# A change to a kernel

A Trainium2 kernel in raw Bass. Each change is traced through the code before it is run; then its result is given, and at the end why.

## The kernel

This version passes the check below. Parts that the changes do not touch are left out, as marked.

~~~python
import numpy as np
def program(nc, ins, out_t):
    import contextlib
    import concourse.bass as bass
    from concourse import mybir
    F32, I32, BF16 = mybir.dt.float32, mybir.dt.int32, mybir.dt.bfloat16
    ALU, ACT, AX = mybir.AluOpType, mybir.ActivationFunctionType, mybir.AxisListType
    NB, T, C = ins["x"].shape
    P = 128
    NT = T // P
    NTT = NB * NT
    H = ins["FkT"].shape[1]
    HC = H // P
    CHUNKS = (0, 2, 1, 3)
    E = ins["routerT"].shape[1]
    F = ins["gateT"].shape[1]
    FC = F // P
    NBLK = NTT + E - 1
    ROW = 2 * C + 4
    NUM = 2 * C
    ROOM = NB * T + P
    PADS = E * ROOM
    SPARE = NBLK - NTT
    LAG = 3
    DEPTH = 6
    EPS, KMAX = 1e-5, 60.0
    HALF = C // 2
    ctx = contextlib.ExitStack()
    with ctx:
        def sb(name, shape, dt=F32):
            return ctx.enter_context(nc.sbuf_tensor(name, shape, dt))
        ident = sb("ident", [P, P])
        ones_bf = sb("ones_bf", [P, P], BF16)
        before_bf = sb("before_bf", [P, P], BF16)
        vecs = sb("vecs", [P, 10])
        derived = sb("derived", [P, 12])
        modc = sb("modc", [P, 6, NB])
# ... lines 38 to 45 left out
        Wr = sb("Wr", [P, C])
        Wo = sb("Wo", [P, C])
        Fk = sb("Fk", [P, H])
        Fv = sb("Fv", [P, HC, C])
        Fr = sb("Fr", [P, C])
        Wg = sb("Wg", [P, F])
        Wu = sb("Wu", [P, F])
        Wd = sb("Wd", [P, FC, C])
        router = sb("router", [P, E])
        h2_all = sb("h2_all", [P, NB * T])
        x3_rows = sb("x3_rows", [P, NB, T])
        gb_rows = sb("gb_rows", [P, NB, C])
        Wd_gb = sb("Wd_gb", [P, 2, FC, C])
        rows = sb("rows", [P, NTT, ROW])
        top = sb("top", [P, NTT])
        slot_i = sb("slot_i", [P, NTT], I32)
        hot = sb("hot", [P, 2, NT * E], BF16)
        seen = sb("seen", [P, 2, E], BF16)
        room_bf = sb("room_bf", [P, E], BF16)
        cand = sb("cand", [P, NT * E])
        best = sb("best", [P, NT])
        slot_f = sb("slot_f", [P, NT])
        hotsum = sb("hotsum", [P, E])
        iota_e = sb("iota_e", [P, NT * E])
        room = sb("room", [P, E])
# ... lines 71 to 79 left out
        table = sb("table", [P, 2], I32)
        up_experts = sb("up_experts", [P, E, 2 * F])
        down_experts = sb("down_experts", [P, FC, E, C])
        WORK = 27 * (T + 8)
        work = sb("work", [P, WORK])
        at = [0]
        def carve(n):
            a = at[0]
            at[0] += n
            assert at[0] <= WORK, (at[0], WORK)
            return work[:, a:a + n]
        def flat(t):
            return t.rearrange("p j c -> p (j c)")
        def tiles(ap):
            return ap.rearrange("p (j c) -> p j c", c=C)
        xtok, ht = tiles(carve(T)), tiles(carve(T))
# ... lines 96 to 99 left out
        n3t, n4t = carve(T), carve(T)
        relus = [carve(T) for _ in range(HC)]
        h2w, x3w = carve(T), carve(T)
        stat = [carve(3 * NT).rearrange("p (j s) -> p j s", s=3) for _ in range(4)]
        rstd = [carve(NT) for _ in range(4)]
        shift = [carve(NT) for _ in range(4)]
        eexp = carve(NT)
        neghalf = sb("neghalf", [P, NT])
        one = sb("one", [P, 1])
        at[0] = 0
        sg = [[carve(T) for _ in range(FC)] for _ in range(2)]
        xb = [carve(ROW) for _ in range(DEPTH)]
        xbT = [carve(P) for _ in range(2)]
        sge = [carve(F) for _ in range(2)]
        acte = [carve(F) for _ in range(2)]
        aT = [carve(F) for _ in range(2)]
        yb = [carve(C) for _ in range(DEPTH)]
        number = [carve(1).bitcast(I32) for _ in range(DEPTH)]
        pad_row = sb("pad_row", [P, NUM])
        pad_id = sb("pad_id", [P, SPARE + E, ROW - NUM])
        bank = [ctx.enter_context(nc.psum_tensor(f"bank{n}", [P, 512], F32)) for n in range(8)]
        bR, bK, bV, bT2, bX2, bT3, bFK, bFK2 = range(8)
        bFV, bLG, bT1, bFR, bT4, bRT = bR, bK, bV, bT2, bX2, bT3
        shared_banks = ((bT1, bFR, bFK, bFK2), (bR, bK, bX2, bT3))
        def tok(n):
            return bank[n][:].rearrange("p (j c) -> p j c", c=C)
        sorted_rows = nc.dram_tensor("sorted_rows", [PADS + (SPARE + E) * P, ROW], F32, kind="Internal").ap()
        class Signal:
            def __init__(self, name, per, unit=1):
                self.sem = ctx.enter_context(nc.semaphore(name))
                self.per, self.unit = per, unit
            def after(self, i, part=None):
                return (i * self.per + (self.per if part is None else part)) * self.unit
        L_small = Signal("L_small", 2, 16)
        L_wmod = Signal("L_wmod", 1, 16)
        L_att = Signal("L_att", 5, 16)
        L_ffn = Signal("L_ffn", 3, 16)
        L_shared = Signal("L_shared", 4, 16)
        L_experts = Signal("L_experts", 3, 16)
        L_pads = Signal("L_pads", 2 + E, 16)
        K_pool = Signal("K_pool", 16)
        K_dve = Signal("K_dve", 32)
        K_act = Signal("K_act", 5)
        K_pe = Signal("K_pe", 1 + NB // 2)
        K_rows = Signal("K_rows", NB)
        K_gbm = Signal("K_gbm", 2)
        K_gb = Signal("K_gb", 2)
        L_gb = Signal("L_gb", NT, 16)
        A_x = Signal("A_x", 1, 16)
        A_xT = Signal("A_xT", 1, 16)
        A_st = [Signal(f"A_st{n}", NT // 2) for n in range(4)]
        A_rs = [Signal(f"A_rs{n}", 4) for n in range(4)]
# ... lines 152 to 187 left out
        B_hot = Signal("B_hot", 4)
        B_seen = Signal("B_seen", 2)
        B_rank = Signal("B_rank", 1)
        B_slot = Signal("B_slot", 3)
        B_table = Signal("B_table", 13)
        B_out = Signal("B_out", NT, 16)
        C_gu = Signal("C_gu", 2 * FC)
        C_sg = Signal("C_sg", FC)
        C_act = Signal("C_act", FC)
        C_dn = Signal("C_dn", 1)
        C_scale = Signal("C_scale", 1)
        C_base = Signal("C_base", 1)
        C_out = Signal("C_out", 1, 16)
        D_x = [Signal(f"D_x{q}", 1, 16) for q in range(DEPTH)]
        D_t = Signal("D_t", 1)
        D_xT = Signal("D_xT", 1)
        D_gu = Signal("D_gu", 1)
        D_sg = Signal("D_sg", 1)
        D_act = Signal("D_act", 1)
        D_at = Signal("D_at", 1)
        D_aT = Signal("D_aT", 1)
        D_dn = Signal("D_dn", 1)
        D_y = Signal("D_y", 2)
        D_out = [Signal(f"D_out{q}", 1, 16) for q in range(DEPTH)]
        g1, b1, g2, b2, tm1, cm1, tdec, tfirst, tm2, cm2 = (vecs[:, n:n + 1] for n in range(10))
        tg1, tb1, tg2, tb2, mA1, mA2, ed, eu, e_td, om1, om2, _ = (derived[:, n:n + 1] for n in range(12))
        SA, CA, GA, SB_, CB, GB = range(6)
        wmod = up_experts[:, 0:2, :].rearrange("p a b -> p (a b)")[:, 0:6 * C]
        scb = h2_all[:].rearrange("p (b c) -> p b c", c=T)[:, :, 0:P]
        def batch(n):
            return 0 <= n < NB
        def block_no(n):
            return 0 <= n < NBLK
        def span(b, n):
            return slice(b * n, (b + 1) * n)
        block = ctx.enter_context(nc.Block())
        @block.sync
        def _(sp):
            def tokens(t, b):
                return t[b].rearrange("(j p) c -> p j c", p=P)
            def load_x(b):
                if b:
                    sp.wait_ge(A_n1.sem, A_n1.after(b - 1))
                sp.dma_start(xtok, tokens(ins["x"], b)).then_inc(A_x.sem, 16)
            def load_xT(b):
                if b:
                    sp.wait_ge(A_x3.sem, A_x3.after(b - 1))
                sp.dma_start(xT, ins["xT"][:, span(b, T)]).then_inc(A_xT.sem, 16)
            def base_out(b):
                sp.wait_ge(C_base.sem, C_base.after(b))
                sp.dma_start(tokens(out_t[0:NB * T].rearrange("(b t) c -> b t c", b=NB), b), tiles(x3_rows[:, b])).then_inc(C_out.sem, 16)
            sp.dma_start(cT[:], ins["cT"]).then_inc(L_small.sem, 16)
            sp.dma_start(vecs[:], ins["vecs"]).then_inc(L_small.sem, 16)
            sp.dma_start(wmod, ins["wmod"]).then_inc(L_wmod.sem, 16)
            load_x(0)
            sp.dma_start(Wk[:], ins["WkT"]).then_inc(L_att.sem, 16)
            sp.dma_start(Wv[:], ins["WvT"]).then_inc(L_att.sem, 16)
            sp.dma_start(Wr[:], ins["WrT"]).then_inc(L_att.sem, 16)
            sp.dma_start(Wo[:], ins["WoT"]).then_inc(L_att.sem, 16)
            sp.dma_start(router[:], ins["routerT"]).then_inc(L_att.sem, 16)
            sp.dma_start(Fk[:], ins["FkT"]).then_inc(L_ffn.sem, 16)
            sp.dma_start(Fv[:], ins["FvT"].rearrange("(k p) c -> p k c", p=P)).then_inc(L_ffn.sem, 16)
            sp.dma_start(Fr[:], ins["FrT"]).then_inc(L_ffn.sem, 16)
            load_xT(0)
            load_x(1)
            sp.dma_start(Wg[:], ins["gateT"]).then_inc(L_shared.sem, 16)
            sp.dma_start(Wu[:], ins["upT"]).then_inc(L_shared.sem, 16)
            sp.dma_start(Wd[:], ins["downT"].rearrange("(k p) c -> p k c", p=P)).then_inc(L_shared.sem, 16)
            sp.dma_start(down_experts[:, 0], ins["down"][:, 0:P, :].rearrange("e p c -> p e c")).then_inc(L_shared.sem, 16)
            sp.dma_start(down_experts[:, 1], ins["down"][:, P:2 * P, :].rearrange("e p c -> p e c")).then_inc(L_experts.sem, 16)
            load_x(2)
            sp.wait_ge(K_rows.sem, K_rows.after(0))
            sp.dma_start(up_experts[:, 0:E // 2, :], ins["gate_up"][0:E // 2].rearrange("e p f -> p e f")).then_inc(L_experts.sem, 16)
            sp.dma_start(up_experts[:, E // 2:, :], ins["gate_up"][E // 2:].rearrange("e p f -> p e f")).then_inc(L_experts.sem, 16)
            sp.wait_ge(K_gb.sem, K_gb.after(0))
            for j in range(NT):
                sp.dma_start(rows[:].rearrange("p (b j) r -> p b j r", j=NT)[:, :, j, C:2 * C], gb_rows[:]).then_inc(L_gb.sem, 16)
            for s in range(LAG, NB):
                load_x(s)
                load_xT(s - LAG + 1)
            sp.wait_ge(K_pool.sem, K_pool.after(0))
            pads = sorted_rows[PADS:, :].rearrange("(k p) r -> p k r", p=P)
            sp.dma_start(pads[:, :, 0:NUM], pad_row[:].rearrange("p (o r) -> p o r", o=1).broadcast_to([P, SPARE + E, NUM])).then_inc(L_pads.sem, 16)
            sp.dma_start(pads[:, :, NUM:], pad_id[:]).then_inc(L_pads.sem, 16)
            for b in range(NB - LAG + 1, NB):
                load_xT(b)
            for b in range(NB // 2):
                base_out(b)
            sp.wait_ge(L_pads.sem, L_pads.after(0, 2))
            sp.wait_ge(B_table.sem, B_table.after(0, 1))
            for e in range(E):
                at_row = nc.s_assert_within(sp.value_load(pad_at[0:1, e:e + 1]), e * ROOM, (e + 1) * ROOM - P,
                                            skip_runtime_bounds_check_because="a count is at most NB * T")
                sp.dma_start(sorted_rows[bass.ds(at_row, P), :], sorted_rows[PADS + (SPARE + e) * P:PADS + (SPARE + e + 1) * P, :]).then_inc(L_pads.sem, 16)
            for b in range(NB // 2, NB):
                base_out(b)
            sp.wait_ge(B_table.sem, B_table.after(0))
            sp.wait_ge(L_pads.sem, L_pads.after(0))
            sp.wait_ge(B_out.sem, B_out.after(NB - 1))
            for j in range(NBLK):
                q, i = j % DEPTH, j // DEPTH
                at_row = nc.s_assert_within(sp.value_load(table[j:j + 1, 1:2]), 0, PADS + (SPARE - 1) * P,
                                            skip_runtime_bounds_check_because="the table makes it as min(row, last)")
                if i:
                    sp.wait_ge(D_y.sem, D_y.after(j - DEPTH))
                sp.dma_start(xb[q], sorted_rows[bass.ds(at_row, P), :]).then_inc(D_x[q].sem, 16)
            for q in range(DEPTH):
                sp.wait_ge(D_out[q].sem, D_out[q].after((NBLK - 1 - q) // DEPTH))
        @block.gpsimd
        def _(pool):
            K = K_pool.sem
            pool.memset(one[:], 1.0).then_inc(K, 1)
            pool.memset(ident[:], 0.0).then_inc(K, 1)
            pool.memset(neghalf[:], -0.5).then_inc(K, 1)
            pool.wait_ge(K, 3)
            pool.affine_select(out=ident[:], in_=ident[:], compare_op=ALU.not_equal, fill=1.0, base=0,
                               pattern=[[-1, P]], channel_multiplier=1).then_inc(K, 1)
            pool.memset(ones_bf[:], 1.0).then_inc(K, 1)
            pool.wait_ge(K, 5)
            pool.affine_select(out=before_bf[:], in_=ones_bf[:], compare_op=ALU.is_gt, fill=0.0, base=0,
                               pattern=[[1, P]], channel_multiplier=-1).then_inc(K, 1)
            pool.memset(pad_row[:], 0.0).then_inc(K, 1)
            pool.iota(pad_id[:].bitcast(I32), pattern=[[P, SPARE + E], [0, ROW - NUM]], base=NB * T, channel_multiplier=1).then_inc(K, 1)
            pool.iota(rows[:, :, NUM:NUM + 1].bitcast(I32), pattern=[[P, NTT], [1, 1]], base=0, channel_multiplier=1).then_inc(K, 1)
            pool.memset(rows[:, :, NUM + 1:ROW], 0.0).then_inc(K, 1)
# ... lines 313 to 317 left out
            S = B_const.sem
# ... lines 319 to 329 left out
            def rs(n, b):
                pool.wait_ge(A_st[n].sem, A_st[n].after(b))
                S = A_rs[n]
                pool.tensor_scalar(rstd[n], stat[n][:, :, 2], 1.0 / C, EPS, ALU.mult, ALU.add).then_inc(S.sem, 1)
                pool.wait_ge(S.sem, S.after(b, 1))
                pool.tensor_tensor(rstd[n], rstd[n], neghalf[:], ALU.pow).then_inc(S.sem, 1)
                pool.wait_ge(S.sem, S.after(b, 2))
                pool.tensor_scalar(shift[n], stat[n][:, :, 1], -1.0, None, ALU.mult).then_inc(S.sem, 1)
                pool.wait_ge(S.sem, S.after(b, 3))
                pool.tensor_tensor(shift[n], shift[n], rstd[n], ALU.mult).then_inc(S.sem, 1)
            def modulate(b):
                if b % 2 == 0:
                    pool.wait_ge(K_rows.sem, K_rows.after(0, None if b else 2))
                pool.wait_ge(A_n1.sem, A_n1.after(b))
                ca, sa = (t[:, b:b + 1, :].broadcast_to([P, NT, C]) for t in (ca_rows, sa_rows))
                pool.tensor_tensor(ht, ht, ca, ALU.mult).then_inc(A_mod.sem, 1)
                pool.wait_ge(A_mod.sem, A_mod.after(b, 1))
                pool.tensor_tensor(ht, ht, sa, ALU.add).then_inc(A_mod.sem, 1)
            def square(c, b):
                pool.wait_ge(A_relu.sem, A_relu.after(b, CHUNKS.index(c) + 1))
                pool.tensor_tensor(relus[c], relus[c], relus[c], ALU.mult).then_inc(A_sqp.sem, 1)
            def scatter(b):
                pool.wait_ge(A_rows.sem, A_rows.after(b))
                if b == 0:
                    pool.wait_ge(L_gb.sem, L_gb.after(0))
                pool.wait_ge(B_slot.sem, B_slot.after(b))
                for n in range(b * NT, (b + 1) * NT):
                    pool.indirect_dma_start(sorted_rows, bass.IndirectOffsetOnAxis(slot_i[:, n:n + 1], 0),
                                            rows[:, n, :], None).then_inc(B_out.sem, 16)
            for s in range(NB + LAG + 1):
                if batch(s - 1):
                    rs(1, s - 1)
                if batch(s - 3):
                    square(1, s - 3)
                    square(3, s - 3)
                if batch(s):
                    rs(0, s)
                if batch(s - 2):
                    rs(2, s - 2)
                if batch(s):
                    modulate(s)
                if batch(s - 3):
                    rs(3, s - 3)
                if batch(s - 4):
                    scatter(s - 4)
            for b in range(NB):
                if b >= 2:
                    pool.wait_ge(C_dn.sem, C_dn.after(b - 2))
                pool.tensor_tensor(Wd_gb[:, b % 2], Wd[:], gb_rows[:, b:b + 1, :].broadcast_to([P, FC, C]), ALU.mult).then_inc(C_scale.sem, 1)
            pool.wait_ge(C_out.sem, C_out.after(NB - 1))
            for j in range(NBLK):
                q = j % DEPTH
                pool.wait_ge(D_y.sem, D_y.after(j))
                pool.indirect_dma_start(out_t, bass.IndirectOffsetOnAxis(number[q], 0), yb[q], None,
                                        compute_op=ALU.add).then_inc(D_out[q].sem, 16)
        @block.vector
        def _(dve):
            def stats(n, b, src):
                S = A_st[n]
                for j in range(0, NT, 2):
                    dve.bn_stats(stat[n][:, j:j + 2].rearrange("p j s -> p (j s)"),
                                 src[:, j:j + 2].rearrange("p j c -> p c j")).then_inc(S.sem, 1)
            K = K_dve.sem
            dve.wait_ge(L_small.sem, L_small.after(0))
            dve.wait_ge(K_act.sem, 1)
            dve.tensor_scalar(sc[:], sc[:], 1.0, None, ALU.add).then_inc(K, 1)
            dve.wait_ge(K, 1)
            dve.reciprocal(sc[:], sc[:]).then_inc(K, 1)
            dve.wait_ge(K, 2)
            dve.tensor_tensor(sc[:], sc[:], cT[:], ALU.mult).then_inc(K, 1)
            dve.wait_ge(K, 3)
            dve.tensor_copy(scb, sc[:].rearrange("p (b o) -> p b o", o=1).broadcast_to([P, NB, P])).then_inc(K, 1)
            dve.wait_ge(K_act.sem, 4)
            dve.tensor_scalar(om1, tm1, -1.0, 1.0, ALU.mult, ALU.add).then_inc(K, 1)
# ... lines 404 to 416 left out
            dve.wait_ge(K, 15)
            dve.tensor_scalar(decay[:], decay[:], ed, None, ALU.mult).then_inc(K, 1)
            dve.wait_ge(A_x.sem, A_x.after(0))
            stats(0, 0, xtok)
# ... lines 421 to 423 left out
            for n in (CA, CB):
                dve.tensor_scalar(modc[:, n], modc[:, n], 1.0, None, ALU.add).then_inc(K, 1)
            k = 19
            for n, s in ((GA, small[:, 0:2 * NB]), (GB, small[:, 2 * NB:4 * NB])):
                sign, mag = s[:, 0:NB], s[:, NB:2 * NB]
                dve.tensor_scalar(sign, modc[:, n], 0.0, 2.0, ALU.is_ge, ALU.mult).then_inc(K, 1)
                dve.wait_ge(K, k + 1)
                dve.tensor_scalar(sign, sign, -1.0, None, ALU.add).then_inc(K, 1)
                dve.tensor_scalar(mag, modc[:, n], -1.0, None, ALU.mult).then_inc(K, 1)
                dve.wait_ge(K, k + 3)
                dve.tensor_tensor(mag, mag, modc[:, n], ALU.max).then_inc(K, 1)
                dve.wait_ge(K, k + 4)
                dve.tensor_scalar(mag, mag, 0.25, None, ALU.max).then_inc(K, 1)
                dve.wait_ge(K, k + 5)
                dve.tensor_tensor(modc[:, n], mag, sign, ALU.mult).then_inc(K, 1)
                k += 6
            dve.wait_ge(L_att.sem, L_att.after(0))
            dve.tensor_scalar(Wo[:], Wo[:], 0.5, None, ALU.mult).then_inc(K, 1)
            dve.wait_ge(K, K_dve.after(0))
            dve.wait_ge(K_pool.sem, K_pool.after(0))
            def norm1_stats(b):
                dve.wait_ge(A_x.sem, A_x.after(b))
                stats(0, b, xtok)
            def norm2_stats(b):
                dve.wait_ge(A_mod.sem, A_mod.after(b))
                stats(1, b, ht)
            def mix1(b):
                dve.wait_ge(A_x1.sem, A_x1.after(b))
                dve.scalar_tensor_tensor(xm, x1p[:, 0:T], mA1, xm, ALU.mult, ALU.add).then_inc(A_mix.sem, 1)
                dve.wait_ge(A_mix.sem, A_mix.after(b, 1))
                dve.scalar_tensor_tensor(xm[HALF:], x1p[HALF:, 2:T + 2], cm1[HALF:], xm[HALF:], ALU.mult, ALU.add).then_inc(A_mix.sem, 1)
            def mix2(b):
                dve.wait_ge(A_x2.sem, A_x2.after(b))
                dve.scalar_tensor_tensor(xm2, x2p[:, 0:T], mA2, xm2, ALU.mult, ALU.add).then_inc(A_mix2.sem, 1)
                dve.wait_ge(A_mix2.sem, A_mix2.after(b, 1))
                dve.scalar_tensor_tensor(xm2[HALF:], x2p[HALF:, 2:T + 2], cm2[HALF:], xm2[HALF:], ALU.mult, ALU.add).then_inc(A_mix2.sem, 1)
            def clamp(b):
                dve.wait_ge(A_kv.sem, A_kv.after(b, 1))
                dve.tensor_scalar(ek, bank[bK][:], KMAX, None, ALU.min).then_inc(A_cl.sem, 1)
            def wkv(b):
                S = A_wkv
# ... lines 465 to 479 left out
            def norm3_stats(b):
                dve.wait_ge(A_wo.sem, A_wo.after(b))
                stats(2, b, tok(bX2))
            def residual(b):
                S = A_x3
                dve.wait_ge(A_th.sem, A_th.after(b))
                dve.wait_ge(A_fv.sem, A_fv.after(b))
                dve.wait_ge(A_xT.sem, A_xT.after(b))
                dve.scalar_tensor_tensor(er2, er2, 1.0, bank[bFV][:], ALU.add, ALU.mult).then_inc(S.sem, 1)
                dve.wait_ge(S.sem, S.after(b, 1))
                dve.scalar_tensor_tensor(er2, er2, 0.5, x2p[:, 1:T + 1], ALU.mult, ALU.add).then_inc(S.sem, 1)
                dve.wait_ge(S.sem, S.after(b, 2))
                dve.scalar_tensor_tensor(x3w, er2, modc[:, GA, b:b + 1], xT, ALU.mult, ALU.add).then_inc(S.sem, 1)
            def norm4_stats(b):
                dve.wait_ge(A_t3.sem, A_t3.after(b))
                stats(3, b, tok(bT3))
            def top_logit(b):
                dve.wait_ge(A_lg.sem, A_lg.after(b))
                lg = bank[bLG][:, 0:NT * E].rearrange("p (j e) -> p j e", e=E)
                dve.tensor_reduce(top[:, span(b, NT)], lg, AX.X, ALU.max).then_inc(A_top.sem, 1)
            def by_tile(t):
                return t.rearrange("p (j e) -> p j e", e=E)
            def over(t):
                return t.rearrange("p (j o) -> p j o", o=1).broadcast_to([P, NT, E])
            def chosen(b):
                S = B_hot
                dve.wait_ge(A_top.sem, A_top.after(b))
                dve.tensor_tensor(by_tile(cand[:]), by_tile(bank[bLG][:, 0:NT * E]), over(top[:, span(b, NT)]), ALU.is_equal).then_inc(S.sem, 1)
                dve.wait_ge(S.sem, S.after(b, 1))
                dve.tensor_tensor(cand[:], cand[:], iota_e[:], ALU.mult).then_inc(S.sem, 1)
                dve.wait_ge(S.sem, S.after(b, 2))
                dve.tensor_reduce(best[:], by_tile(cand[:]), AX.X, ALU.max).then_inc(S.sem, 1)
                dve.wait_ge(S.sem, S.after(b, 3))
                dve.tensor_tensor(by_tile(hot[:, b % 2]), by_tile(iota_e[:]), over(best[:]), ALU.is_equal).then_inc(S.sem, 1)
            def seen_so_far(b):
                S = B_seen
                dve.wait_ge(B_hot.sem, B_hot.after(b))
                dve.tensor_reduce(hotsum[:], by_tile(hot[:, b % 2]).rearrange("p j e -> p e j"), AX.X, ALU.add).then_inc(S.sem, 1)
                dve.wait_ge(S.sem, S.after(b, 1))
                dve.tensor_tensor(seen[:, (b + 1) % 2], seen[:, b % 2], hotsum[:], ALU.add).then_inc(S.sem, 1)
            def slots(b):
                S = B_slot
                dve.wait_ge(B_rank.sem, B_rank.after(b))
                dve.tensor_tensor(cand[:], bank[bRT][:, 0:NT * E], hot[:, b % 2], ALU.mult).then_inc(S.sem, 1)
                dve.wait_ge(S.sem, S.after(b, 1))
                dve.tensor_reduce(slot_f[:], by_tile(cand[:]), AX.X, ALU.add).then_inc(S.sem, 1)
                dve.wait_ge(S.sem, S.after(b, 2))
                dve.tensor_copy(slot_i[:, span(b, NT)], slot_f[:]).then_inc(S.sem, 1)
            def scored_rows(b):
                S = A_rows
                dve.wait_ge(A_es.sem, A_es.after(b))
                dve.tensor_scalar(eexp, eexp, 1.0, None, ALU.add).then_inc(S.sem, 1)
                dve.wait_ge(S.sem, S.after(b, 1))
                dve.reciprocal(eexp, eexp).then_inc(S.sem, 1)
                dve.wait_ge(S.sem, S.after(b, 2))
                dve.wait_ge(A_rt.sem, A_rt.after(b))
                dve.tensor_tensor(rows[:, span(b, NT), 0:C], tok(bRT),
                                  eexp.rearrange("p (j o) -> p j o", o=1).broadcast_to([P, NT, C]), ALU.mult).then_inc(S.sem, 1)
            dve.wait_ge(B_const.sem, B_const.after(0))
            for s in range(NB + LAG):
# ... lines 540 to 564 left out
            def shared_act(b):
                q = b % 2
                for c in range(FC):
                    dve.wait_ge(C_sg.sem, C_sg.after(b, c + 1))
                    dve.wait_ge(C_gu.sem, C_gu.after(b, FC + c + 1))
                    dve.tensor_tensor(sg[q][c], sg[q][c], bank[shared_banks[q][FC + c]][:], ALU.mult).then_inc(C_act.sem, 1)
            def shared_base(b):
                dve.wait_ge(C_dn.sem, C_dn.after(b))
                dve.tensor_tensor(x3_rows[:, b], bank[shared_banks[b % 2][0]][:], x3_rows[:, b], ALU.add).then_inc(C_base.sem, 1)
            shared_act(0)
            slots(NB - 1)
            S = B_table.sem
            counts = bank[bRT][:, NT * E:(NT + 1) * E]
            dve.tensor_tensor(pad_at[:], counts[0:1], room[0:1], ALU.add).then_inc(S, 1)
            dve.tensor_scalar(count_i[:], counts, float(P - 1), None, ALU.add).then_inc(S, 1)
            dve.wait_ge(S, 2)
            dve.tensor_scalar(count_i[:], count_i[:], P.bit_length() - 1, None, ALU.logical_shift_right).then_inc(S, 1)
            dve.wait_ge(S, 3)
            dve.tensor_copy(nblk[:], count_i[:]).then_inc(S, 1)
# ... lines 584 to 586 left out
            dve.wait_ge(S, 6)
            dve.tensor_scalar(past[:], bend[:], block_id[:], None, ALU.is_le).then_inc(S, 1)
            dve.wait_ge(S, 7)
            dve.tensor_tensor(skip[:], skip[:], past[:], ALU.mult).then_inc(S, 1)
            dve.tensor_reduce(passed[:, 0:1], past[:], AX.X, ALU.add).then_inc(S, 1)
            dve.wait_ge(S, 9)
            dve.tensor_reduce(passed[:, 1:2], skip[:], AX.X, ALU.add).then_inc(S, 1)
            dve.tensor_scalar(table[:, 0:1], passed[:, 0:1], float(E - 1), None, ALU.min).then_inc(S, 1)
            dve.wait_ge(S, 10)
            dve.scalar_tensor_tensor(passed[:, 1:2], block_id[:], float(P), passed[:, 1:2], ALU.mult, ALU.add).then_inc(S, 1)
            dve.wait_ge(S, 12)
            dve.tensor_scalar(table[:, 1:2], passed[:, 1:2], float(PADS + (SPARE - 1) * P), None, ALU.min).then_inc(S, 1)
            shared_base(0)
            shared_act(1)
            shared_base(1)
            for b in range(2, NB, 2):
                shared_act(b)
                shared_act(b + 1)
                shared_base(b)
                shared_base(b + 1)
            def expert_act(j):
                q = j % DEPTH
                dve.wait_ge(D_sg.sem, D_sg.after(j))
                dve.tensor_tensor(acte[j % 2], sge[j % 2], bank[2 + j % 2][:, F:2 * F], ALU.mult).then_inc(D_act.sem, 1)
            def expert_aT(j):
                dve.wait_ge(D_at.sem, D_at.after(j))
                dve.tensor_copy(aT[j % 2], bank[4 + j % 2][:, 0:F]).then_inc(D_aT.sem, 1)
            def expert_y(j):
                q = j % DEPTH
                if j >= DEPTH:
                    dve.wait_ge(D_out[q].sem, D_out[q].after(j // DEPTH - 1))
                dve.tensor_copy(number[q], xb[q][:, NUM:NUM + 1].bitcast(I32)).then_inc(D_y.sem, 1)
                dve.wait_ge(D_dn.sem, D_dn.after(j))
                dve.tensor_tensor(yb[q], bank[6 + j % 2][:, 0:C], xb[q][:, C:2 * C], ALU.mult).then_inc(D_y.sem, 1)
            for s in range(NBLK + 3):
                if block_no(s - 2):
                    expert_aT(s - 2)
                if block_no(s - 1):
                    expert_act(s - 1)
                if block_no(s - 3):
                    expert_y(s - 3)
        @block.scalar
        def _(act):
            K = K_act.sem
            act.wait_ge(L_small.sem, L_small.after(0))
            act.activation(sc[:], cT[:], ACT.Exp, scale=-1.0).then_inc(K, 1)
            act.activation(e_td, tdec, ACT.Exp).then_inc(K, 1)
            act.wait_ge(K, 2)
            act.activation(eu, tfirst, ACT.Exp).then_inc(K, 1)
# ... lines 636 to 638 left out
            def modulation_rows(n):
                act.wait_ge(K_pe.sem, 2 + n)
                v = bank[1 + n][:].rearrange("p (b m c) -> p b m c", b=2, m=2)
                act.copy(sa_rows[:, 2 * n:2 * n + 2, :], v[:, :, 0]).then_inc(K_rows.sem, 1)
                act.activation(ca_rows[:, 2 * n:2 * n + 2, :], v[:, :, 1], ACT.Identity, bias=one[:]).then_inc(K_rows.sem, 1)
            modulation_rows(0)
            def gb_copy(n):
                act.wait_ge(K_gbm.sem, n + 1)
                act.copy(gb_rows[:, n * NT:(n + 1) * NT, :], tok(5 + n)).then_inc(K_gb.sem, 1)
            def norm_rows(done, n, b, src, dst):
                act.wait_ge(A_rs[n].sem, A_rs[n].after(b))
                for j in range(NT):
                    act.activation(dst[:, j * C:(j + 1) * C], src[:, j * C:(j + 1) * C], ACT.Identity,
                                   bias=shift[n][:, j:j + 1], scale=rstd[n][:, j:j + 1]).then_inc(done.sem, 1)
            def x1(b):
                act.wait_ge(A_t1.sem, A_t1.after(b))
                if b:
                    act.wait_ge(A_wo.sem, A_wo.after(b - 1))
                act.activation(x1p[:, 1:T + 1], bank[bT1][:], ACT.Identity, bias=b1, scale=g1).then_inc(A_x1.sem, 1)
                act.activation(xm, bank[bT1][:], ACT.Identity, bias=tb1, scale=tg1).then_inc(A_x1.sem, 1)
            def tanh_r(b):
                act.wait_ge(A_r.sem, A_r.after(b))
                if b:
                    act.wait_ge(A_wkv.sem, A_wkv.after(b - 1))
                act.activation(er, bank[bR][:], ACT.Tanh, scale=0.5).then_inc(A_tanh.sem, 1)
            def exp_k(b):
                act.wait_ge(A_cl.sem, A_cl.after(b))
                act.activation(ek, ek, ACT.Exp).then_inc(A_exp.sem, 1)
            def x2(b):
                act.wait_ge(A_t2.sem, A_t2.after(b))
                act.activation(x2p[:, 1:T + 1], bank[bT2][:], ACT.Identity, bias=b2, scale=g2).then_inc(A_x2.sem, 1)
                act.activation(xm2, bank[bT2][:], ACT.Identity, bias=tb2, scale=tg2).then_inc(A_x2.sem, 1)
            def tanh_r2(b):
                act.wait_ge(A_fr.sem, A_fr.after(b))
                act.activation(er2, bank[bFR][:], ACT.Tanh, scale=0.5).then_inc(A_th.sem, 1)
            def relu(c, b):
                k = CHUNKS.index(c)
                act.wait_ge(A_fk.sem, A_fk.after(b, k + 1))
                act.activation(relus[c], bank[(bFK, bFK2)[k % 2]][:], ACT.Relu).then_inc(A_relu.sem, 1)
            def square(c, b):
                act.wait_ge(A_relu.sem, A_relu.after(b, CHUNKS.index(c) + 1))
                act.activation(relus[c], relus[c], ACT.Square).then_inc(A_sqa.sem, 1)
            def keep_x3(b):
                act.wait_ge(A_st[3].sem, A_st[3].after(b))
                act.copy(x3_rows[:, b], bank[bT3][:]).then_inc(A_keep.sem, 1)
            def h2(b):
                act.wait_ge(A_t4.sem, A_t4.after(b))
                s, t = modc[:, CB, b:b + 1], modc[:, SB_, b:b + 1]
                act.activation(h2w, bank[bT4][:], ACT.Identity, bias=t, scale=s).then_inc(A_h2.sem, 1)
                act.activation(h2_all[:, span(b, T)], bank[bT4][:], ACT.Identity, bias=t, scale=s).then_inc(A_h2.sem, 1)
            def exp_top(b):
                act.wait_ge(A_top.sem, A_top.after(b))
                act.activation(eexp, top[:, span(b, NT)], ACT.Exp, scale=-1.0).then_inc(A_es.sem, 1)
# ... lines 692 to 729 left out
            def shared_silu(b):
                q = b % 2
                if b >= 2:
                    act.wait_ge(C_dn.sem, C_dn.after(b - 2))
                for c in range(FC):
                    act.wait_ge(C_gu.sem, C_gu.after(b, c + 1))
                    act.activation(sg[q][c], bank[shared_banks[q][c]][:], ACT.Silu).then_inc(C_sg.sem, 1)
            act.wait_ge(A_rows.sem, A_rows.after(NB - 1))
            for b in range(NB):
                shared_silu(b)
            def expert_xT(j):
                act.wait_ge(D_t.sem, D_t.after(j))
                act.copy(xbT[j % 2], bank[j % 2][:, 0:P]).then_inc(D_xT.sem, 1)
            def expert_silu(j):
                act.wait_ge(D_gu.sem, D_gu.after(j))
                act.activation(sge[j % 2], bank[2 + j % 2][:, 0:F], ACT.Silu).then_inc(D_sg.sem, 1)
            for s in range(NBLK + 1):
                if block_no(s):
                    expert_xT(s)
                if block_no(s - 1):
                    expert_silu(s - 1)
        @block.tensor
        def _(pe):
            def mm(out, w, x, start=True, stop=True):
                return pe.matmul(out, w, x, start=start, stop=stop)
            def turn(out, src):
                for j in range(NT):
                    last = pe.transpose(out[:, j * P:(j + 1) * P], src[:, j * P:(j + 1) * P], ident[:])
                return last
            pe.wait_ge(K_dve.sem, 4)
            pe.wait_ge(L_wmod.sem, L_wmod.after(0))
            for n in range(6):
                last = mm(bank[0][:, n * NB:(n + 1) * NB], wmod[:, n * C:(n + 1) * C], sc[:])
            last.then_inc(K_pe.sem, 1)
            for b in range(NB):
                last = mm(bank[1 + b // 2][:, b % 2 * 2 * C:(b % 2 + 1) * 2 * C], scb[:, b], wmod[:, 0:2 * C])
                if b % 2:
                    last.then_inc(K_pe.sem, 1)
            pe.wait_ge(K_pool.sem, K_pool.after(0))
            pe.wait_ge(K_rows.sem, K_rows.after(0))
            pe.wait_ge(K_dve.sem, K_dve.after(0))
            for b in range(NB):
                last = mm(bank[5 + b // NT][:, b % NT * C:(b % NT + 1) * C], modc[:, GB, b:b + 1].broadcast_to([P, P]), ident[:])
                if b % NT == NT - 1:
                    last.then_inc(K_gbm.sem, 1)
            pe.wait_ge(L_att.sem, L_att.after(0))
            pe.wait_ge(L_ffn.sem, L_ffn.after(0))
            pe.wait_ge(L_small.sem, L_small.after(0))
            def t1(b):
                pe.wait_ge(A_n2.sem, A_n2.after(b))
                if b:
                    pe.wait_ge(A_wkv.sem, A_wkv.after(b - 1, 1))
                turn(bank[bT1], flat(ht)).then_inc(A_t1.sem, 1)
            def key1(b):
                pe.wait_ge(A_mix.sem, A_mix.after(b))
                mm(bank[bK][:], Wk[:], xm).then_inc(A_kv.sem, 1)
            def value1(b):
                mm(bank[bV][:], Wv[:], xm).then_inc(A_kv.sem, 1)
            def gate1(b):
                mm(bank[bR][:], Wr[:], xm).then_inc(A_r.sem, 1)
            def wo(b):
                pe.wait_ge(A_wkv.sem, A_wkv.after(b))
                for j in range(NT):
                    o, c = bank[bX2][:, j * P:(j + 1) * P], slice(j * P, (j + 1) * P)
                    pe.matmul(o, x1p[:, 1 + j * P:1 + (j + 1) * P], ident[:], start=True, stop=False, is_transpose=True)
                    last = mm(o, num[:, c], Wo[:], start=False)
                last.then_inc(A_wo.sem, 1)
            def t2(b):
                pe.wait_ge(A_n3.sem, A_n3.after(b))
                turn(bank[bT2], n3t).then_inc(A_t2.sem, 1)
            def key2(k, b):
                c = CHUNKS[k]
                if k == 0:
                    pe.wait_ge(A_mix2.sem, A_mix2.after(b))
                elif k >= 2:
                    pe.wait_ge(A_relu.sem, A_relu.after(b, k - 1))
                mm(bank[(bFK, bFK2)[k % 2]][:], Fk[:, c * P:(c + 1) * P], xm2).then_inc(A_fk.sem, 1)
            def gate2(b):
                mm(bank[bFR][:], Fr[:], xm2).then_inc(A_fr.sem, 1)
            def values2(b, *chunks):
                for c in chunks:
                    done = A_sqa if c % 2 == 0 else A_sqp
                    pe.wait_ge(done.sem, done.after(b, c // 2 + 1))
                    mm(bank[bFV][:], Fv[:, c], relus[c], start=c == 0, stop=c == HC - 1).then_inc(A_fv.sem, 1)
            def t3(b):
                pe.wait_ge(A_x3.sem, A_x3.after(b))
                if b:
                    pe.wait_ge(B_slot.sem, B_slot.after(b - 1, 1))
                turn(bank[bT3], x3w).then_inc(A_t3.sem, 1)
            def t4(b):
                pe.wait_ge(A_n4.sem, A_n4.after(b))
                turn(bank[bT4], n4t).then_inc(A_t4.sem, 1)
            def route(b):
                pe.wait_ge(A_h2.sem, A_h2.after(b))
                for j in range(NT):
                    last = mm(bank[bLG][:, j * E:(j + 1) * E], h2w[:, j * P:(j + 1) * P], router[:])
                last.then_inc(A_lg.sem, 1)
            def back(b):
                turn(bank[bRT], h2w).then_inc(A_rt.sem, 1)
            def rank(b):
# ... lines 830 to 838 left out
                if b == NB - 1:
                    last = mm(bank[bRT][:, NT * E:(NT + 1) * E], ones_bf[:], seen[:, NB % 2])
                last.then_inc(B_rank.sem, 1)
            def shared_up(b):
                q = b % 2
                if b >= 2:
                    pe.wait_ge(C_base.sem, C_base.after(b - 2))
                h = h2_all[:, span(b, T)]
                for n, w in enumerate((Wg, Wu)):
                    for c in range(FC):
                        mm(bank[shared_banks[q][n * FC + c]][:], w[:, c * P:(c + 1) * P], h).then_inc(C_gu.sem, 1)
            def shared_down(b):
                q = b % 2
                pe.wait_ge(C_act.sem, C_act.after(b))
                pe.wait_ge(C_scale.sem, C_scale.after(b))
                for j in range(NT):
                    for c in range(FC):
                        last = mm(bank[shared_banks[q][0]][:, j * C:(j + 1) * C], sg[q][c][:, j * P:(j + 1) * P], Wd_gb[:, q, c],
                                  start=c == 0, stop=c == FC - 1)
                last.then_inc(C_dn.sem, 1)
            for s in range(NB + LAG):
                if batch(s - 2):
                    key2(0, s - 2)
                if s - 3 == NB - 1:
                    pe.wait_ge(L_shared.sem, L_shared.after(0))
                    shared_up(0)
                if batch(s - 3):
                    t4(s - 3)
                if batch(s - 2):
                    key2(1, s - 2)
# ... lines 869 to 907 left out
            def row_in(j):
                q = j % DEPTH
                pe.wait_ge(D_x[q].sem, D_x[q].after(j // DEPTH))
                pe.transpose(bank[j % 2][:, 0:P], xb[q][:, 0:P], ident[:]).then_inc(D_t.sem, 1)
            def expert_of(j):
                e = pe.value_load(table[j:j + 1, 0:1])
                return nc.s_assert_within(e, 0, E - 1, skip_runtime_bounds_check_because="the sorting makes it as min(count, E-1)")
            def gate_up(j, e):
                pe.wait_ge(D_xT.sem, D_xT.after(j))
                mm(bank[2 + j % 2][:], xbT[j % 2], up_experts[:, bass.ds(e, 1), :].rearrange("p o f -> p (o f)")).then_inc(D_gu.sem, 1)
            def turn_act(j):
                pe.wait_ge(D_act.sem, D_act.after(j))
                for c in range(FC):
                    last = pe.transpose(bank[4 + j % 2][:, c * P:(c + 1) * P], acte[j % 2][:, c * P:(c + 1) * P], ident[:])
                last.then_inc(D_at.sem, 1)
            def down(j, e):
                pe.wait_ge(D_aT.sem, D_aT.after(j))
                if j >= 2:
                    pe.wait_ge(D_y.sem, D_y.after(j - 2))
                for c in range(FC):
                    last = mm(bank[6 + j % 2][:, 0:C], aT[j % 2][:, c * P:(c + 1) * P],
                              down_experts[:, c, bass.ds(e, 1), :].rearrange("p o f -> p (o f)"), start=c == 0, stop=c == FC - 1)
                last.then_inc(D_dn.sem, 1)
            pe.wait_ge(C_base.sem, C_base.after(NB - 1))
            for s in range(NBLK + 4):
                if block_no(s - 1):
# ... lines 934 to 944 left out
def kernel(**inputs):
# ... lines 946 to 948 left out
    def t(name):
        return np.ascontiguousarray(np.asarray(inputs[name]).T)
# ... lines 951 to 970 left out
    ins = {n: nc.dram_tensor(f"in_{n}", a.shape, mybir.dt.float32, kind="ExternalInput").ap() for n, a in arrays.items()}
    out_t = nc.dram_tensor("out_t", (nb * nt + (2 * ne - 1) * 128, c), mybir.dt.float32, kind="ExternalOutput").ap()
# ... lines 973 to 976 left out
~~~

## The check

Each version is built for the chip and then run in the instruction-level simulator with its race detector on. The run must end, and the outputs must be finite and agree with the reference within bounds. A version can fail by a data race, a semaphore race, a deadlock, NaN or inf, wrong values, a read of memory that it has not written, or a refusal by the build. The simulator fills memory that was never written with NaN and refuses most reads of bytes that still belong to an earlier tile.

## Change 1, to the kernel above

~~~diff
--- before.py
+++ after.py
@@ -22,7 +22,8 @@
     PADS = E * ROOM
     SPARE = NBLK - NTT
     LAG = 3
-    DEPTH = 6
+    DEPTH = 8
+    LEAD = 3
     EPS, KMAX = 1e-5, 60.0
     HALF = C // 2
     ctx = contextlib.ExitStack()
@@ -55,7 +56,7 @@
         h2_all = sb("h2_all", [P, NB * T])
         x3_rows = sb("x3_rows", [P, NB, T])
         gb_rows = sb("gb_rows", [P, NB, C])
-        Wd_gb = sb("Wd_gb", [P, 2, FC, C])
+        Wd_gb = sb("Wd_gb", [P, NB, FC, C])
         rows = sb("rows", [P, NTT, ROW])
         top = sb("top", [P, NTT])
         slot_i = sb("slot_i", [P, NTT], I32)
@@ -113,6 +114,7 @@
         sge = [carve(F) for _ in range(2)]
         acte = [carve(F) for _ in range(2)]
         aT = [carve(F) for _ in range(2)]
+        xbase = [carve(C) for _ in range(DEPTH)]
         yb = [carve(C) for _ in range(DEPTH)]
         number = [carve(1).bitcast(I32) for _ in range(DEPTH)]
         pad_row = sb("pad_row", [P, NUM])
@@ -124,6 +126,7 @@
         def tok(n):
             return bank[n][:].rearrange("p (j c) -> p j c", c=C)
         sorted_rows = nc.dram_tensor("sorted_rows", [PADS + (SPARE + E) * P, ROW], F32, kind="Internal").ap()
+        sorted_base = nc.dram_tensor("sorted_base", [PADS + (SPARE + E) * P, C], F32, kind="Internal").ap()
         class Signal:
             def __init__(self, name, per, unit=1):
                 self.sem = ctx.enter_context(nc.semaphore(name))
@@ -197,8 +200,9 @@
         C_dn = Signal("C_dn", 1)
         C_scale = Signal("C_scale", 1)
         C_base = Signal("C_base", 1)
-        C_out = Signal("C_out", 1, 16)
+        C_out = Signal("C_out", NT, 16)
         D_x = [Signal(f"D_x{q}", 1, 16) for q in range(DEPTH)]
+        D_base = [Signal(f"D_base{q}", 1, 16) for q in range(DEPTH)]
         D_t = Signal("D_t", 1)
         D_xT = Signal("D_xT", 1)
         D_gu = Signal("D_gu", 1)
@@ -207,7 +211,7 @@
         D_at = Signal("D_at", 1)
         D_aT = Signal("D_aT", 1)
         D_dn = Signal("D_dn", 1)
-        D_y = Signal("D_y", 2)
+        D_y = Signal("D_y", 3)
         D_out = [Signal(f"D_out{q}", 1, 16) for q in range(DEPTH)]
         g1, b1, g2, b2, tm1, cm1, tdec, tfirst, tm2, cm2 = (vecs[:, n:n + 1] for n in range(10))
         tg1, tb1, tg2, tb2, mA1, mA2, ed, eu, e_td, om1, om2, _ = (derived[:, n:n + 1] for n in range(12))
@@ -233,9 +237,6 @@
                 if b:
                     sp.wait_ge(A_x3.sem, A_x3.after(b - 1))
                 sp.dma_start(xT, ins["xT"][:, span(b, T)]).then_inc(A_xT.sem, 16)
-            def base_out(b):
-                sp.wait_ge(C_base.sem, C_base.after(b))
-                sp.dma_start(tokens(out_t[0:NB * T].rearrange("(b t) c -> b t c", b=NB), b), tiles(x3_rows[:, b])).then_inc(C_out.sem, 16)
             sp.dma_start(cT[:], ins["cT"]).then_inc(L_small.sem, 16)
             sp.dma_start(vecs[:], ins["vecs"]).then_inc(L_small.sem, 16)
             sp.dma_start(wmod, ins["wmod"]).then_inc(L_wmod.sem, 16)
@@ -271,26 +272,37 @@
             sp.dma_start(pads[:, :, NUM:], pad_id[:]).then_inc(L_pads.sem, 16)
             for b in range(NB - LAG + 1, NB):
                 load_xT(b)
-            for b in range(NB // 2):
-                base_out(b)
             sp.wait_ge(L_pads.sem, L_pads.after(0, 2))
             sp.wait_ge(B_table.sem, B_table.after(0, 1))
             for e in range(E):
                 at_row = nc.s_assert_within(sp.value_load(pad_at[0:1, e:e + 1]), e * ROOM, (e + 1) * ROOM - P,
                                             skip_runtime_bounds_check_because="a count is at most NB * T")
                 sp.dma_start(sorted_rows[bass.ds(at_row, P), :], sorted_rows[PADS + (SPARE + e) * P:PADS + (SPARE + e + 1) * P, :]).then_inc(L_pads.sem, 16)
-            for b in range(NB // 2, NB):
-                base_out(b)
             sp.wait_ge(B_table.sem, B_table.after(0))
             sp.wait_ge(L_pads.sem, L_pads.after(0))
             sp.wait_ge(B_out.sem, B_out.after(NB - 1))
-            for j in range(NBLK):
-                q, i = j % DEPTH, j // DEPTH
-                at_row = nc.s_assert_within(sp.value_load(table[j:j + 1, 1:2]), 0, PADS + (SPARE - 1) * P,
-                                            skip_runtime_bounds_check_because="the table makes it as min(row, last)")
-                if i:
+            def block_row(j):
+                return nc.s_assert_within(sp.value_load(table[j:j + 1, 1:2]), 0, PADS + (SPARE - 1) * P,
+                                          skip_runtime_bounds_check_because="the table makes it as min(row, last)")
+            def load_rows(j):
+                q = j % DEPTH
+                at_row = block_row(j)
+                if j >= DEPTH:
                     sp.wait_ge(D_y.sem, D_y.after(j - DEPTH))
                 sp.dma_start(xb[q], sorted_rows[bass.ds(at_row, P), :]).then_inc(D_x[q].sem, 16)
+            def load_base(j):
+                q = j % DEPTH
+                at_row = block_row(j)
+                if j >= DEPTH:
+                    sp.wait_ge(D_y.sem, D_y.after(j - DEPTH))
+                sp.dma_start(xbase[q], sorted_base[bass.ds(at_row, P), :]).then_inc(D_base[q].sem, 16)
+            for j in range(LEAD):
+                load_rows(j)
+            sp.wait_ge(C_out.sem, C_out.after(NB - 1))
+            for j in range(NBLK):
+                if block_no(j + LEAD):
+                    load_rows(j + LEAD)
+                load_base(j)
             for q in range(DEPTH):
                 sp.wait_ge(D_out[q].sem, D_out[q].after((NBLK - 1 - q) // DEPTH))
         @block.gpsimd
@@ -348,6 +360,11 @@
             def square(c, b):
                 pool.wait_ge(A_relu.sem, A_relu.after(b, CHUNKS.index(c) + 1))
                 pool.tensor_tensor(relus[c], relus[c], relus[c], ALU.mult).then_inc(A_sqp.sem, 1)
+            def scale_down(b):
+                if b == 0:
+                    pool.wait_ge(L_shared.sem, L_shared.after(0))
+                    pool.wait_ge(K_gb.sem, K_gb.after(0))
+                pool.tensor_tensor(Wd_gb[:, b], Wd[:], gb_rows[:, b:b + 1, :].broadcast_to([P, FC, C]), ALU.mult).then_inc(C_scale.sem, 1)
             def scatter(b):
                 pool.wait_ge(A_rows.sem, A_rows.after(b))
                 if b == 0:
@@ -372,16 +389,17 @@
                     rs(3, s - 3)
                 if batch(s - 4):
                     scatter(s - 4)
+                if batch(s - 1):
+                    scale_down(s - 1)
             for b in range(NB):
-                if b >= 2:
-                    pool.wait_ge(C_dn.sem, C_dn.after(b - 2))
-                pool.tensor_tensor(Wd_gb[:, b % 2], Wd[:], gb_rows[:, b:b + 1, :].broadcast_to([P, FC, C]), ALU.mult).then_inc(C_scale.sem, 1)
-            pool.wait_ge(C_out.sem, C_out.after(NB - 1))
+                pool.wait_ge(C_base.sem, C_base.after(b))
+                for j in range(NT):
+                    pool.indirect_dma_start(sorted_base, bass.IndirectOffsetOnAxis(slot_i[:, b * NT + j:b * NT + j + 1], 0),
+                                            x3_rows[:, b, j * C:(j + 1) * C], None).then_inc(C_out.sem, 16)
             for j in range(NBLK):
                 q = j % DEPTH
                 pool.wait_ge(D_y.sem, D_y.after(j))
-                pool.indirect_dma_start(out_t, bass.IndirectOffsetOnAxis(number[q], 0), yb[q], None,
-                                        compute_op=ALU.add).then_inc(D_out[q].sem, 16)
+                pool.indirect_dma_start(out_t, bass.IndirectOffsetOnAxis(number[q], 0), yb[q], None).then_inc(D_out[q].sem, 16)
         @block.vector
         def _(dve):
             def stats(n, b, src):
@@ -608,9 +626,6 @@
                 q = j % DEPTH
                 dve.wait_ge(D_sg.sem, D_sg.after(j))
                 dve.tensor_tensor(acte[j % 2], sge[j % 2], bank[2 + j % 2][:, F:2 * F], ALU.mult).then_inc(D_act.sem, 1)
-            def expert_aT(j):
-                dve.wait_ge(D_at.sem, D_at.after(j))
-                dve.tensor_copy(aT[j % 2], bank[4 + j % 2][:, 0:F]).then_inc(D_aT.sem, 1)
             def expert_y(j):
                 q = j % DEPTH
                 if j >= DEPTH:
@@ -618,9 +633,10 @@
                 dve.tensor_copy(number[q], xb[q][:, NUM:NUM + 1].bitcast(I32)).then_inc(D_y.sem, 1)
                 dve.wait_ge(D_dn.sem, D_dn.after(j))
                 dve.tensor_tensor(yb[q], bank[6 + j % 2][:, 0:C], xb[q][:, C:2 * C], ALU.mult).then_inc(D_y.sem, 1)
+                dve.wait_ge(D_y.sem, D_y.after(j, 2))
+                dve.wait_ge(D_base[q].sem, D_base[q].after(j // DEPTH))
+                dve.tensor_tensor(yb[q], yb[q], xbase[q], ALU.add).then_inc(D_y.sem, 1)
             for s in range(NBLK + 3):
-                if block_no(s - 2):
-                    expert_aT(s - 2)
                 if block_no(s - 1):
                     expert_act(s - 1)
                 if block_no(s - 3):
@@ -743,7 +759,12 @@
             def expert_silu(j):
                 act.wait_ge(D_gu.sem, D_gu.after(j))
                 act.activation(sge[j % 2], bank[2 + j % 2][:, 0:F], ACT.Silu).then_inc(D_sg.sem, 1)
-            for s in range(NBLK + 1):
+            def expert_aT(j):
+                act.wait_ge(D_at.sem, D_at.after(j))
+                act.copy(aT[j % 2], bank[4 + j % 2][:, 0:F]).then_inc(D_aT.sem, 1)
+            for s in range(NBLK + 2):
+                if block_no(s - 2):
+                    expert_aT(s - 2)
                 if block_no(s):
                     expert_xT(s)
                 if block_no(s - 1):
@@ -853,7 +874,7 @@
                 pe.wait_ge(C_scale.sem, C_scale.after(b))
                 for j in range(NT):
                     for c in range(FC):
-                        last = mm(bank[shared_banks[q][0]][:, j * C:(j + 1) * C], sg[q][c][:, j * P:(j + 1) * P], Wd_gb[:, q, c],
+                        last = mm(bank[shared_banks[q][0]][:, j * C:(j + 1) * C], sg[q][c][:, j * P:(j + 1) * P], Wd_gb[:, b, c],
                                   start=c == 0, stop=c == FC - 1)
                 last.then_inc(C_dn.sem, 1)
             for s in range(NB + LAG):
~~~

### Trace

1. Hunks in order.
- DEPTH goes 6 to 8, and LEAD = 3 is new.
- Wd_gb goes from 2 slots to NB.
- xbase is carved, and DRAM tensor sorted_base is added.
- C_out per becomes NT, D_base[q] is new, D_y per goes 2 to 3.
- SP: base_out is removed. load_rows and load_base are split, with a C_out wait between them.
- Pool: scale_down moves into the phase loop. The base is scattered to sorted_base by slot_i. The final scatter to out_t loses compute_op.
- DVE: expert_aT is removed, and expert_y gains an add of xbase.
- ACT: expert_aT is added and the loop runs to NBLK + 2.
- PE: shared_down reads Wd_gb[:, b, c].

2. Sizes. The banks and Signals fit C = 128, T = 512, NT = 4, NB = 8, F = 256, FC = 2. The second carve is sg 2048, xb 8*260 = 2080, xbT 256, sge, acte and aT 512 each, xbase 1024, yb 1024, number 8. That is 7976 words against WORK = 27*520 = 14040, so the assert holds. Wd_gb grows by 6 KiB per partition. The full SBUF total cannot be formed, since lines are left out and E is not printed, but the printed tensors leave room for moderate E. Semaphores grow by 12.

3. Do the larger xb slots hit live phase-A buffers? xb spans words 2048 to 4127, clear of sg at 0 to 2047. The first load follows `sp.wait_ge(B_out.sem, B_out.after(NB - 1))`, which needs the last A_rows and B_slot, so the phase-A work arena is finished. xbase is loaded later still, after C_out.

4. SP order for the rings. It issues load_rows(0), (1), (2), then waits C_out at 8*4*16 = 512. Pool reaches those scatters after its loop and needs only C_base, which DVE gives from shared work. No SP instruction after that wait feeds it. Trip j = 0: load_rows(3), load_base(0). Trip j = 5: load_rows(8) waits D_y.after(0) = 3, and base 0 was issued five trips earlier. Trip j = 8: load_base(8) waits D_y 3 as well. On the last three trips `block_no(j + LEAD)` is false and only bases load. No cycle.

5. D_y values. expert_y(j) increments at the number copy, the product and the add. `D_y.after(j, 2)` is 3j + 2, so the add sees the product. Pool waits 3j + 3, so yb is final before it leaves. Reuse of yb and number at j + 8 waits D_out[q] for the earlier trip. xb and xbase are overwritten only after 3(j-8) + 3. The DMA completion semaphores are separate per slot, which avoids the mixed counts the Trainium skill warns of in "DMA: Bandwidth & Descriptors".

6. scale_down(b) runs at s = b + 1. Its first call waits L_shared and K_gb. SP issues the four L_shared loads after load_x(1), which needs A_n1(0), which follows Pool's rs(0, 0) at s = 0. K_gb comes from gb_copy, whose call sites are left out, so its position is not judged. Each b has its own Wd_gb slot, so removing the C_dn wait loses nothing. shared_down waits C_scale.after(b) = b + 1, matching slot b. All operands are SBUF, legal for Pool.

7. ACT takes expert_aT. It reads PSUM bank 4 + j%2 and writes SBUF, both legal. Could turn_act(k+2) overwrite that bank while aT(k) reads it? turn_act waits D_act(k+2), DVE waits D_sg(k+2), and silu(k+2) is issued at s = k + 3 while aT(k) is at s = k + 2 on ACT's FIFO queue. Ordered.

8. The aT buffer. Formerly DVE ran y(k), which waits D_dn(k), before aT(k+2). Now ACT's aT(k+2) waits only D_at(k+2). If PE issues down(k) before turn_act(k+2), matmuls complete in program order and D_at covers it. The PE loop body is partly left out. Its bound `NBLK + 4` and first test `s - 1` fit row_in, gate_up, turn_act, down at s, s-1, s-3 and s-4, which puts down(k) a trip ahead of turn_act(k+2). On that layout the ACT order also has no cycle: aT(k) precedes xT(k+2), and turn_act(k) precedes gate_up(k+2). This rests on unseen lines.

9. Base scatter. x3_rows[:, b, j*C:(j+1)*C] holds tile j with tokens on partitions, and slot_i column b*NT + j is the one scatter(b) uses for rows[:, n]. `pool.wait_ge(C_base.sem, C_base.after(b))` follows the in-place add. Base and row land at the same sorted index, so real tokens combine correctly. Each token has one chosen expert, so its out_t row is written once and dropping accumulation keeps its value.

10. Who writes every byte of sorted_base that load_base reads? The only writer is the C_out scatter, which writes one row per real token: NB*T = 4096 rows out of PADS + (SPARE + E)*P. load_base reads P whole rows at `bass.ds(at_row, P)`. Take an expert with 500 tokens: its fourth block reads ranks 384 to 511, while only 384 to 499 were written, so twelve rows are untouched. Spare blocks start at PADS or above, where no token slot lies, so all 128 of their rows are untouched.

11. Does some pad copy cover them? In sorted_rows, `pads[:, :, 0:NUM]`, `pads[:, :, NUM:]` and the E copies at pad_at supply zeros and ids. Every one of those destinations is sorted_rows. None names sorted_base, and no visible memset does. With NBLK = NTT + E - 1 fixed blocks over NTT*P tokens, (E-1)*P of the rows read are pads whatever the routing. For E above 1, reading unwritten rows is certain on every schedule.

12. Following those values: unwritten memory is NaN, xbase[q] receives NaN on pad partitions, and `dve.tensor_tensor(yb[q], yb[q], xbase[q], ALU.add)` turns the former zero product into NaN. number[q] on those partitions is NB*T or more, so Pool writes NaN rows into the tail of out_t, an ExternalOutput with (2*ne-1)*128 such rows. Token rows stay finite. The host slicing is left out, so a check that looks only at the first NB*T rows could miss this. The DVE add still meets NaN on the way.

13. Weighing. The certain fault is the pad part of sorted_base: read unwritten, then NaN in the add and in out_t. It could be labelled an unwritten read, but the NaN fill makes NaN the likelier report. The aT reuse and the K_gb placement are only possible faults behind unseen lines. The forecast is a failure by NaN, with some chance that padding rows are ignored.

Verdict before the run: it produces NaN or inf (chance of passing: 25 in 100).

### Result

The version produced NaN or inf.

~~~text
NonfiniteError: sorted_base has 9088 nan elements, 55.46875%
~~~

## Trying a fix

Step 10 found this fault, though step 12 expected NaN to reach the add: 9088 elements at C = 128 are 71 rows, 55.46875% of one 128-row block, so `load_base`'s source fits 57 token rows. `sorted_base` needs zero rows wherever `sorted_rows` gets pads.

~~~diff
--- before.py
+++ after.py
@@ -140,5 +140,5 @@
         L_shared = Signal("L_shared", 4, 16)
         L_experts = Signal("L_experts", 3, 16)
-        L_pads = Signal("L_pads", 2 + E, 16)
+        L_pads = Signal("L_pads", 3 + 2 * E, 16)
         K_pool = Signal("K_pool", 16)
         K_dve = Signal("K_dve", 32)
@@ -271,7 +271,9 @@
             sp.dma_start(pads[:, :, 0:NUM], pad_row[:].rearrange("p (o r) -> p o r", o=1).broadcast_to([P, SPARE + E, NUM])).then_inc(L_pads.sem, 16)
             sp.dma_start(pads[:, :, NUM:], pad_id[:]).then_inc(L_pads.sem, 16)
+            sp.dma_start(sorted_base[PADS:PADS + SPARE * P, :].rearrange("(k p) c -> p k c", p=P),
+                         pad_row[:, 0:C].rearrange("p (o c) -> p o c", o=1).broadcast_to([P, SPARE, C])).then_inc(L_pads.sem, 16)
             for b in range(NB - LAG + 1, NB):
                 load_xT(b)
-            sp.wait_ge(L_pads.sem, L_pads.after(0, 2))
+            sp.wait_ge(L_pads.sem, L_pads.after(0, 3))
             sp.wait_ge(B_table.sem, B_table.after(0, 1))
             for e in range(E):
@@ -279,4 +281,5 @@
                                             skip_runtime_bounds_check_because="a count is at most NB * T")
                 sp.dma_start(sorted_rows[bass.ds(at_row, P), :], sorted_rows[PADS + (SPARE + e) * P:PADS + (SPARE + e + 1) * P, :]).then_inc(L_pads.sem, 16)
+                sp.dma_start(sorted_base[bass.ds(at_row, P), :], pad_row[:, 0:C]).then_inc(L_pads.sem, 16)
             sp.wait_ge(B_table.sem, B_table.after(0))
             sp.wait_ge(L_pads.sem, L_pads.after(0))
~~~

Zeros from `pad_row` now fill the P rows after each expert's tokens and every spare block that `load_base` can read. Token scatters hit other rows. `L_pads` counts 3 + 2 * E transfers, and its existing full wait precedes every load. The first wait must be 3, or the new transfer could fill its count. Ring reuse and the moved `expert_aT`, partly behind left-out PE lines, remain the main risk; passing is likely. Chance of passing: 84 in 100.

The patched version passed the check.

The run confirms that the zero fills cover every block that it read, though no chip ran the patched version. That token scatters hit other rows rests partly on left-out lines of `rank`; the race detector reported no clash. It cures the fault and keeps the change whole. Two points need correcting or mending. "wherever `sorted_rows` gets pads" is too wide: the last `E * P` template rows are rightly left unwritten, so `sorted_base` could be allocated shorter. The wait at 3 also holds the `sorted_rows` copies for a zero fill they do not read.

## Why change 1 failed

The check rules that never-written DRAM holds NaN. Before the change `base_out` wrote `out_t` directly; the only block reads took `sorted_rows`, pads included.

On a chip the stale rows would reach only pad partitions of `yb`. Their ids start at `NB * T`, so by the printed code token rows keep their values and only the tail of `out_t` gets garbage. The host slicing is left out, and no chip run was made.

The trace in hindsight. The forecast was right, by the real cause: steps 10 and 11 decided it. Step 12 is false in "The DVE add still meets NaN on the way": the message names `sorted_base`, so the run ended at the DMA read before any add used that block. Its worry that a check of the first `NB*T` rows "could miss this" is settled for the same reason. Step 12's NaN rows in the tail of `out_t` and step 13's "then NaN in the add and in out_t" are false likewise: the run ended before either.

Step 8 (`aT` reuse) rested on left-out PE lines, and step 6 left `gb_copy` unjudged. The patched version keeps both, and its simulator run showed neither as a fault. Step 10's claim on spare blocks leans partly on left-out table lines.

To carry over. When a change adds a second buffer read in whole blocks at the same indices as a padded one, check that every row that those reads can reach is written in the new buffer too, pad rows included, and that each read waits for the writes of its rows.
